# Edge-softmax phase of the first graph layer: how the exponential weights travel from the transposed PSUM tile to the weighting multiply

A Trainium2 kernel in raw Bass, reviewed for correctness before it was run.

## The reference

~~~python
import numpy as np
import jax
import jax.numpy as jnp
def _softmax(x, axis=-1):
    return jax.nn.softmax(x, axis=axis)
def _gelu(x):
    return jax.nn.gelu(x, approximate=True)
def _silu(x):
    return jax.nn.silu(x)
def _sigmoid(x):
    return jax.nn.sigmoid(x)
def _layernorm(x, axis=-1, eps=1e-05):
    m = jnp.mean(x, axis=axis, keepdims=True)
    v = jnp.var(x, axis=axis, keepdims=True)
    return (x - m) / jnp.sqrt(v + eps)
def _scatter_add(tgt, idx, src, axis=0):
    return tgt.at[idx].add(src)
def _segment_sum(src, seg, n):
    return jax.ops.segment_sum(src, seg, n)
kernel_name = 'mk_gnn_ffn_d2_gnn_r64_708143'
def setup_inputs(seed: int=0):
    np.random.seed(seed)
    _w = jnp.asarray
    def _rec_inputs():
        import jax
        import jax.numpy as jnp
        _gk = jax.random.key(seed)
        x = -8.776e-05 + 1 * jax.random.normal(jax.random.fold_in(_gk, 1), (10000, 512), jnp.float32)
        _s = jax.random.randint(jax.random.fold_in(_gk, 2), (2500,), 0, 10000, jnp.int32)
        _d = jax.random.randint(jax.random.fold_in(_gk, 3), (2500,), 0, 10000, jnp.int32)
        _loop = jnp.arange(10000, dtype=jnp.int32)
        src = jnp.concatenate([_s, _d, _loop])
        dst = jnp.concatenate([_d, _s, _loop])
        _o = jnp.argsort(dst, stable=True)
        src = src[_o]
        dst = dst[_o]
        return (x, src, dst)
    x, src, dst = _rec_inputs()
    def _L0_gnn_setup():
        import jax, jax.numpy as jnp
        import numpy as np
        N, E, D, H = (10000, 2500, 512, 8)
        C = D // H
        key = jax.random.key(seed)
        ks = jax.random.split(key, 5)
        x = jax.random.normal(ks[0], (N, D), dtype=jnp.float32)
        edge_index = jax.random.randint(ks[1], (2, E), 0, N, dtype=jnp.int64 if jax.config.jax_enable_x64 else jnp.int32)
        scale = 1.0 / np.sqrt(D).astype(np.float32)
        W_l = jax.random.normal(ks[2], (D, D), dtype=jnp.float32) * scale
        W_r = jax.random.normal(ks[3], (D, D), dtype=jnp.float32) * scale
        att = jax.random.normal(ks[4], (H, C), dtype=jnp.float32) * np.float32(1.0 / np.sqrt(C))
        bias = jnp.zeros((D,), dtype=jnp.float32)
        return {'x': x, 'edge_index': edge_index, 'W_l': W_l, 'W_r': W_r, 'att': att, 'bias': bias}
    _L0_gnn_all = _L0_gnn_setup()
    _L0_gnn_in = {k: v for k, v in _L0_gnn_all.items() if k in ('W_l', 'W_r', 'att', 'bias')}
    del _L0_gnn_all
    def _L0_ffn_setup():
        import jax, jax.numpy as jnp
        import numpy as np
        B, S, D = (8, 64, 512)
        H = 32
        O = 512
        E = 8
        TOP_K = 1
        key = jax.random.key(seed)
        ks = jax.random.split(key, 8)
        sc = 0.02
        return {'x': jax.random.normal(ks[0], (B, S, D), dtype=jnp.float32), 'Wr': jax.random.normal(ks[1], (D, E), dtype=jnp.float32) * sc, 'br': jnp.zeros((E,), dtype=jnp.float32), 'W1': jax.random.normal(ks[2], (E, D, H), dtype=jnp.float32) * sc, 'b1': jnp.zeros((E, H), dtype=jnp.float32), 'W2': jax.random.normal(ks[3], (E, H, O), dtype=jnp.float32) * sc, 'b2': jnp.zeros((E, O), dtype=jnp.float32)}
    _L0_ffn_all = _L0_ffn_setup()
    _L0_ffn_in = {k: v for k, v in _L0_ffn_all.items() if k in ('Wr', 'br', 'W1', 'b1', 'W2', 'b2')}
    del _L0_ffn_all
    def _L1_gnn_setup():
        import jax, jax.numpy as jnp
        import numpy as np
        N_NODES = 50000
        N_EDGES = 6250
        IN_DIM = 512
        OUT_DIM = 512
        key = jax.random.key(seed)
        k1, k2, k3, k4 = jax.random.split(key, 4)
        x = jax.random.normal(k1, (N_NODES, IN_DIM), dtype=jnp.float32)
        edge_index = jax.random.randint(k2, (2, N_EDGES), 0, N_NODES, dtype=jnp.int64)
        W = jax.random.normal(k3, (OUT_DIM, IN_DIM), dtype=jnp.float32) / np.sqrt(IN_DIM)
        b = jax.random.normal(k4, (OUT_DIM,), dtype=jnp.float32) * 0.01
        return {'x': x, 'edge_index': edge_index, 'W': W, 'b': b}
    _L1_gnn_all = _L1_gnn_setup()
    _L1_gnn_in = {k: v for k, v in _L1_gnn_all.items() if k in ('W', 'b')}
    del _L1_gnn_all
    def _L1_ffn_setup():
        import jax, jax.numpy as jnp
        import numpy as np
        K_ACTIVE = 2
        CAP_FACTOR = 4
        def _route(x, hash_proj, k):
            logits = jnp.einsum('td,hde->hte', x, hash_proj)
            cand = jnp.argmax(logits, axis=-1)
            scores = jnp.take_along_axis(logits, cand[..., None], axis=-1)[..., 0]
            cand_t = cand.T
            scores_t = scores.T
            top_s, top_i = jax.lax.top_k(scores_t, k)
            sel = jnp.take_along_axis(cand_t, top_i, axis=1)
            return sel
        def _moe(x, sel, W1, W2):
            T, d = x.shape
            E = W1.shape[0]
            k = sel.shape[1]
            C = CAP_FACTOR * T * k // E
            se = sel.reshape(-1)
            oh = jax.nn.one_hot(se, E, dtype=jnp.int32)
            pos = jnp.take_along_axis(jnp.cumsum(oh, axis=0) - 1, se[:, None], axis=1)[:, 0]
            keep = pos < C
            posc = jnp.where(keep, pos, 0)
            xr = jnp.repeat(x, k, axis=0)
            xr = jnp.where(keep[:, None], xr, 0.0)
            buf = jnp.zeros((E, C, d), x.dtype).at[se, posc].add(xr)
            h = jax.nn.gelu(jnp.einsum('ecd,edf->ecf', buf, W1), approximate=False)
            y = jnp.einsum('ecf,efd->ecd', h, W2)
            out = y[se, posc] * keep[:, None].astype(x.dtype)
            return out.reshape(T, k, d)
        key = jax.random.key(seed)
        k1, k2, k3, k4 = jax.random.split(key, 4)
        B, S, D, F, E, H = (4, 32, 512, 32, 64, 4)
        hidden_states = jax.random.normal(k1, (B, S, D), dtype=jnp.float32)
        hash_proj = jax.random.normal(k2, (H, D, E), dtype=jnp.float32)
        W1 = jax.random.normal(k3, (E, D, F), dtype=jnp.float32) * (1.0 / np.sqrt(D))
        W2 = jax.random.normal(k4, (E, F, D), dtype=jnp.float32) * (1.0 / np.sqrt(F))
        return {'hidden_states': hidden_states, 'hash_proj': hash_proj, 'W1': W1, 'W2': W2}
    _L1_ffn_all = _L1_ffn_setup()
    _L1_ffn_in = {k: v for k, v in _L1_ffn_all.items() if k in ('hash_proj', 'W1', 'W2')}
    del _L1_ffn_all
    return {'x': x, 'src': src, 'dst': dst, 'L0_gnn_W_l': _L0_gnn_in['W_l'], 'L0_gnn_W_r': _L0_gnn_in['W_r'], 'L0_gnn_att': _L0_gnn_in['att'], 'L0_gnn_bias': _L0_gnn_in['bias'], 'L0_ffn_Wr': _L0_ffn_in['Wr'], 'L0_ffn_br': _L0_ffn_in['br'], 'L0_ffn_W1': _L0_ffn_in['W1'], 'L0_ffn_b1': _L0_ffn_in['b1'], 'L0_ffn_W2': _L0_ffn_in['W2'], 'L0_ffn_b2': _L0_ffn_in['b2'], 'L1_gnn_W': _L1_gnn_in['W'], 'L1_gnn_b': _L1_gnn_in['b'], 'L1_ffn_hash_proj': _L1_ffn_in['hash_proj'], 'L1_ffn_W1': _L1_ffn_in['W1'], 'L1_ffn_W2': _L1_ffn_in['W2']}
def reference(x, src, dst, L0_gnn_W_l, L0_gnn_W_r, L0_gnn_att, L0_gnn_bias, L0_ffn_Wr, L0_ffn_br, L0_ffn_W1, L0_ffn_b1, L0_ffn_W2, L0_ffn_b2, L1_gnn_W, L1_gnn_b, L1_ffn_hash_proj, L1_ffn_W1, L1_ffn_W2):
    import jax
    import jax.numpy as jnp
    def _L0_gnn_ref(x, edge_index, W_l, W_r, att, bias):
        import jax, jax.numpy as jnp
        import numpy as np
        N, E, D, H = (10000, 2500, 512, 8)
        C = D // H
        n = x.shape[0]
        self_idx = jnp.arange(n, dtype=edge_index.dtype)
        src = jnp.concatenate([edge_index[0], self_idx])
        dst = jnp.concatenate([edge_index[1], self_idx])
        x_l = (x @ W_l).reshape(n, H, C)
        x_r = (x @ W_r).reshape(n, H, C)
        m = jax.nn.leaky_relu(x_l[src] + x_r[dst], negative_slope=0.2)
        alpha = jnp.einsum('ehc,hc->eh', m, att)
        amax = jax.lax.stop_gradient(jax.ops.segment_max(alpha, dst, num_segments=n))
        ea = jnp.exp(alpha - amax[dst])
        denom = jax.ops.segment_sum(ea, dst, num_segments=n)
        w = ea / jnp.maximum(denom[dst], 1e-16)
        out = jax.ops.segment_sum(w[:, :, None] * x_l[src], dst, num_segments=n)
        out = out.reshape(n, H * C) + bias
        return jax.nn.elu(out) + x
    def _L0_ffn_ref(x, Wr, br, W1, b1, W2, b2):
        import jax, jax.numpy as jnp
        import numpy as np
        B, S, D = (8, 64, 512)
        H = 32
        O = 512
        E = 8
        TOP_K = 1
        b, s, d = x.shape
        xf = x.reshape(-1, d)
        router_logits = xf @ Wr + br
        topk_logits, topk_idx = jax.lax.top_k(router_logits, TOP_K)
        topk_gates = jax.nn.softmax(topk_logits, axis=1)
        out = jnp.zeros((xf.shape[0], O), dtype=x.dtype)
        for k in range(TOP_K):
            idx_k = topk_idx[:, k]
            gate_k = topk_gates[:, k:k + 1]
            for e in range(E):
                h = jax.nn.relu(xf @ W1[e] + b1[e])
                oe = h @ W2[e] + b2[e]
                mask = (idx_k == e)[:, None]
                out = out + jnp.where(mask, gate_k * oe, 0.0)
        return out.reshape(b, s, O)
    def _L1_gnn_ref(x, edge_index, W, b):
        import jax, jax.numpy as jnp
        import numpy as np
        N_NODES = 50000
        N_EDGES = 6250
        IN_DIM = 512
        OUT_DIM = 512
        n = x.shape[0]
        loops = jnp.arange(n, dtype=edge_index.dtype)
        row = jnp.concatenate([edge_index[0], loops])
        col = jnp.concatenate([edge_index[1], loops])
        deg = jax.ops.segment_sum(jnp.ones(row.shape[0], dtype=x.dtype), row, num_segments=n)
        dis = jax.lax.rsqrt(deg)
        norm = dis[row] * dis[col]
        h = x @ W.T + b
        out = jax.ops.segment_sum(norm[:, None] * h[row], col, num_segments=n)
        return jax.nn.relu(out)
    def _L1_ffn_ref(hidden_states, hash_proj, W1, W2):
        import jax, jax.numpy as jnp
        import numpy as np
        K_ACTIVE = 2
        CAP_FACTOR = 4
        def _route(x, hash_proj, k):
            logits = jnp.einsum('td,hde->hte', x, hash_proj)
            cand = jnp.argmax(logits, axis=-1)
            scores = jnp.take_along_axis(logits, cand[..., None], axis=-1)[..., 0]
            cand_t = cand.T
            scores_t = scores.T
            top_s, top_i = jax.lax.top_k(scores_t, k)
            sel = jnp.take_along_axis(cand_t, top_i, axis=1)
            return sel
        def _moe(x, sel, W1, W2):
            T, d = x.shape
            E = W1.shape[0]
            k = sel.shape[1]
            C = CAP_FACTOR * T * k // E
            se = sel.reshape(-1)
            oh = jax.nn.one_hot(se, E, dtype=jnp.int32)
            pos = jnp.take_along_axis(jnp.cumsum(oh, axis=0) - 1, se[:, None], axis=1)[:, 0]
            keep = pos < C
            posc = jnp.where(keep, pos, 0)
            xr = jnp.repeat(x, k, axis=0)
            xr = jnp.where(keep[:, None], xr, 0.0)
            buf = jnp.zeros((E, C, d), x.dtype).at[se, posc].add(xr)
            h = jax.nn.gelu(jnp.einsum('ecd,edf->ecf', buf, W1), approximate=False)
            y = jnp.einsum('ecf,efd->ecd', h, W2)
            out = y[se, posc] * keep[:, None].astype(x.dtype)
            return out.reshape(T, k, d)
        B, S, D = hidden_states.shape
        x = hidden_states.reshape(B * S, D)
        sel = _route(x, hash_proj, K_ACTIVE)
        expert_outputs = _moe(x, sel, W1, W2)
        out = expert_outputs.mean(axis=1)
        return out.reshape(B, S, D)
    edge_index = jnp.stack([src, dst])
    x = x + _L0_gnn_ref(_layernorm(x, axis=-1), edge_index, L0_gnn_W_l, L0_gnn_W_r, L0_gnn_att, L0_gnn_bias)
    x = x + _L0_ffn_ref(_layernorm(x, axis=-1)[None], L0_ffn_Wr, L0_ffn_br, L0_ffn_W1, L0_ffn_b1, L0_ffn_W2, L0_ffn_b2)[0]
    x = x + _L1_gnn_ref(_layernorm(x, axis=-1), edge_index, L1_gnn_W, L1_gnn_b)
    x = x + _L1_ffn_ref(_layernorm(x, axis=-1)[None], L1_ffn_hash_proj, L1_ffn_W1, L1_ffn_W2)[0]
    return x
_drawn_inputs = setup_inputs
def setup_inputs(seed=0):
    import zlib
    import numpy as np
    out = dict(_drawn_inputs(seed))
    spreads = {'L0_gnn_bias': (0.0, 0.1),
     'L0_ffn_br': (0.0, 0.1),
     'L0_ffn_b1': (0.0, 0.382),
     'L0_ffn_b2': (0.0, 0.1)}
    factors = {'L1_gnn_b': 3.787}
    for name, (base, spread) in spreads.items():
        noise = np.random.default_rng([zlib.crc32(name.encode()), seed]).standard_normal(out[name].shape)
        drawn = base * np.exp(spread * noise) if base else spread * noise
        out[name] = jnp.asarray(drawn.astype(out[name].dtype))
    for name, factor in factors.items():
        out[name] = (out[name] * factor).astype(out[name].dtype)
    return out
~~~

## The kernel before

This version passed the check below.

Parts that the change does not touch are left out, as marked.

~~~python
import numpy as np
from contextlib import ExitStack
import concourse.bass as bass
from concourse import mybir
from concourse.alu_op_type import AluOpType as ALU
ACT = mybir.ActivationFunctionType
F32 = mybir.dt.float32
BF16 = mybir.dt.bfloat16
I32 = mybir.dt.int32
U32 = mybir.dt.uint32
AX = mybir.AxisListType
P = 128
N, D = 10000, 512
E = 15000
H, C = 8, 64
DK = D // P
NT = -(-N // P)
NP = NT * P
TAIL = N - (NT - 1) * P
CE = C + 1
XE = H * CE
AW = XE + H
EP, EC = 120, E // 120
ET = -(-E // P)
EQ = -(-ET // 4)
FL = EP * P
NONE = ET * P
NE, FH = 8, 32
FC = NE * FH
ME, MH, MF = 64, 4, 32
MC = ME * MF
CAP = 4 * N * 2 // ME
SLOTS = -(-CAP // P)
WR = 6
LISTED = (2 * N + ME * (P - 1)) // P
DROPPED = 200000.0
SKIP = 20000.0
BIG = 1.0e30
EPS = 1e-5
SLOPE = 0.2
# ... lines 41 to 51 left out
def gnn_ffn(nc, x, xTt, src, dst, Wl, Wr, att, gbias, Wc0, b1c, W2e, b2e, WT, bG, hashp, M1, M2, out):
    ctx = ExitStack()
    with ctx:
        def sb(name, shape, dt=F32, on=None):
            return (on or ctx).enter_context(nc.sbuf_tensor(name, shape, dt))
        phase = []
        def sem(name):
            phase.append(nc.alloc_semaphore(name=name))
# ... lines 60 to 65 left out
        def sems(name, n):
            return [sem(f"{name}{i}") for i in range(n)]
        psum = ctx.enter_context(nc.psum_tensor("psum", [P, 8, 512], F32))
        bank = [psum[:, i, :] for i in range(8)]
        pair = [psum[:, 4 + 2 * i:6 + 2 * i, 0:XE // 2] for i in range(2)]
        XL = nc.dram_tensor("xl_rows", [NP, D], F32).ap()
        XR = nc.dram_tensor("xr_rows", [NP, D], F32).ap()
        XX = nc.dram_tensor("residual_rows", [NP, D], F32).ap()
        EO = nc.dram_tensor("edge_sums0", [NONE + 16, AW], F32).ap()
        X2 = nc.dram_tensor("x2_rows", [NP, D], F32).ap()
        GR = nc.dram_tensor("gcn_rows", [NP, D], F32).ap()
        EO2 = nc.dram_tensor("edge_sums1", [NONE + 16, D], F32).ap()
        FD = nc.dram_tensor("flat_dst", [FL + P], F32).ap()
        FS = nc.dram_tensor("flat_src", [FL + P], F32).ap()
        RRR = nc.dram_tensor("window_resets", [EP, 2 * P], F32).ap()
# ... lines 81 to 115 left out
        w_att, w_proj, w_rest = (nc.alloc_semaphore(name=n) for n in ("w_att", "w_proj", "w_rest"))
        w_wl, w_wr = sem("w_wl"), sem("w_wr")
        def mm4(ps, lhs, rhs):
            for k in range(DK):
# ... lines 120 to 193 left out
        (a_cs, a_cw, a_bn, a_mv, a_ve, a_rs, a_nm, a_sc, a_mm, a_xl, a_xr, a_m, a_lr, a_la, a_al, a_dis, a_aw,
         a_cp, a_sc2, a_re, a_lr2, a_so, a_ni, a_ab, a_xb) = (
            sem("a_" + n) for n in ("cs cw bn mv ve rs nm sc mm xl xr m lr la al dis aw cp sc2 re lr2 so ni ab xb").split())
        (c_pool, c_id, c_int, c_ef, c_pad, c_flat, c_win, c_ne, c_rr, c_tab, c_len, c_dg, c_dgm, c_mk, c_mkt, c_tr,
         c_kd, c_idx, c_st, h_oh, h_mm, h_deg) = (
            sem("i_" + n) for n in ("pool id int ef pad flat win ne rr tab len dg dgm mk mkt tr kd idx st oh mm deg").split())
        EG = -(-EC // 4)
        def counted_in(t):
# ... lines 202 to 453 left out
                        dve.wait_ge(a_st[s], 16 * (t // 4))
                        dve.wait_ge(a_sr[s], 16 * (t // 4))
                        dve.wait_ge(a_m, t - 3)
                    nc.vector.scalar_tensor_tensor(xl[:, s, :], bank[2 + h], rs[:, s, :], gb_b[:],
                                                   ALU.mult, ALU.add).then_inc(a_xl, 1)
                    nc.vector.scalar_tensor_tensor(xr[:, s, :], bank[4 + h], rs[:, s, :], gb_b[:],
                                                   ALU.mult, ALU.subtract).then_inc(a_xr, 1)
                def add(t):
                    s, h = t % 4, t % 2
                    dve.wait_ge(a_xl, t + 1)
                    dve.wait_ge(a_xr, t + 1)
                    if t >= 2:
                        dve.wait_ge(a_la, t - 1)
                    nc.vector.tensor_tensor(mm[:, h, :], xl[:, s, :], xr[:, s, :], ALU.add)\
                        .then_inc(a_m, 1)
                def leaky(t):
                    h = t % 2
                    dve.wait_ge(a_m, t + 1)
                    nc.vector.scalar_tensor_tensor(mm[:, h, :], mm[:, h, :], SLOPE, mm[:, h, :],
                                                   ALU.mult, ALU.max).then_inc(a_lr, 1)
                def logit(t):
                    dve.wait_ge(a_la, t + 1)
                    nc.vector.tensor_reduce(selfa[:, t, :], heads(la[:, t % 2, :]), AX.X, ALU.add).then_inc(a_al, 1)
                def centred(t):
                    if t == 0:
                        centre(wl, 6, 1)
                        centre(wr, 7, 2)
                tiles_in_turn(NT, ((0, stats), (1, centred), (2, evac_r), (0, gather_stats), (2, add), (0, onehots),
                                   (4, logit), (2, leaky), (3, tables), (0, counted), (0, block_att)))
                dve.wait_ge(a_al, NT)
                dve.wait_ge(a_ab, 4 * DK)
                dve.wait_ge(c_kd, 2)
                dve.wait_ge(a_ni, 1)
            @block.tensor
            def _(pe):
                pe.wait_ge(c_id, 1)
                for w, b, loaded in ((wl, 6, w_wl), (wr, 7, w_wr)):
                    pe.wait_ge(loaded, 16)
                    for k in range(DK):
                        last = nc.tensor.matmul(bank[b], ones[:], w[:, k, :], start=(k == 0), stop=(k == DK - 1))
                    last.then_inc(a_cs, 1)
                def project(t):
                    h = t % 2
                    pe.wait_ge(a_lt[t % 4], 16 * (t // 4 + 1))
                    if t >= 2:
                        pe.wait_ge(a_xl, t - 1)
                        pe.wait_ge(a_xr, t - 1)
                    if t == 0:
                        pe.wait_ge(a_cw, 1)
                    mm4(bank[2 + h], xT[:, t % 4, :, :], wl)
                    if t == 0:
                        pe.wait_ge(a_cw, 2)
                    mm4(bank[4 + h], xT[:, t % 4, :, :], wr).then_inc(a_mm, 1)
                def count(t):
                    q = counted_in(t)
                    if q is None:
                        return
                    pe.wait_ge(h_oh, q + 1)
                    if q == 0:
                        pe.wait_ge(c_mk, 1)
                    to = bank[1][:, P:P + NT] if q % 2 == 0 else bank[0][:, 0:NT]
                    for c in columns(q):
                        last = nc.tensor.matmul(to, ohl[:, q % 4, c % 4, :], ohh[:, q % 4, c % 4, :], start=(c == 0),
                                                stop=(c == EC - 1), skip_group_check=True)
                    last.then_inc(h_mm, 1)
                def tables(t):
                    if t == 7:
                        pe.wait_ge(c_dg, 1)
                        nc.tensor.matmul(bank[1][:, 0:EP], ones[0:EP, :], dgf[:], start=True, stop=True).then_inc(c_dgm, 1)
                        for a, rows in enumerate((win[:, 1, 0:P], win[:, 0, 0:P])):
                            last = nc.tensor.transpose(bank[6][:, a * EP:(a + 1) * EP], rows, ident[0:EP, 0:EP])
                        last.then_inc(c_tr, 1)
                    if t == 9:
                        pe.wait_ge(c_mk, 1)
                        nc.tensor.transpose(bank[7][:, 0:P], mk[:], ident[:]).then_inc(c_mkt, 1)
                    if t == 74:
                        pe.wait_ge(h_deg, 1)
                        pe.wait_ge(c_kd, 2)
                        pe.wait_ge(c_idx, 1)
                        nc.tensor.matmul(bank[6][:, 0:NT], upto[:], cin[:], start=True, stop=True)
                        nc.tensor.matmul(bank[7][:, 0:NT], ones[:], cin[:], start=True, stop=True).then_inc(a_cp, 1)
                tiles_in_turn(NT, ((0, project), (1, count), (0, tables)))
        end_phase(pa)
        ml = sb("ml", [P, AW])
        mg = sb("mg", [P, AW])
        pb = ExitStack()
        gl = sb("gl", [P, 16, D], F32, pb)
        gr = sb("gr", [P, 8, D], F32, pb)
        md = sb("md", [P, 2, 4, P], F32, pb)
        rst = sb("rst", [P, 2, 2 * P], F32, pb)
        me = sb("me", [P, 4, D], F32, pb)
        mT = sb("mT", [P, 8, DK, P], F32, pb)
        mR = sb("mR", [P, 8, DK, P], F32, pb)
        pf = sb("pf", [P, 2, P], F32, pb)
        mx = sb("mx", [P, 2, P], F32, pb)
        dd = sb("dd", [P, 2, P], F32, pb)
        ea = sb("ea", [P, 2, P], F32, pb)
        sm = sb("sm", [P, 2, 4, P], F32, pb)
        vv = sb("vv", [P, 8, XE], F32, pb)
        wt = sb("wt", [P, 2, 4, H], F32, pb)
        eo = sb("eo", [P, 2, 4, AW], F32, pb)
        b_gl, b_gr = sems("b_gl", 16), sems("b_gr", 8)
        b_md, b_rs, b_st = sems("b_md", 2), sems("b_rs", 2), sems("b_st", 2)
        (b_m, b_t, b_mT, b_at, b_pf, b_mx, b_d, b_e, b_et, b_wt, b_wo, b_mo, b_S, b_v, b_s, b_r, b_0) = (
            sem("b_" + n) for n in "m t mT at pf mx d e et wt wo mo S v s r 0".split())
        def quad(u):
            return range(4 * u, min(4 * u + 4, ET)) if 0 <= u < EQ else ()
        with nc.Block() as block:
            @block.sync
            def _(sp):
                def tables(u):
                    h = u % 2
                    if u >= 2:
                        sp.wait_ge(b_S, u - 1)
                    sp.dma_start(md[:, h, :, :].rearrange("p j c -> p (j c)"),
                                 FD[4 * u * P:4 * (u + 1) * P].partition_broadcast(P)).then_inc(b_md[h], 16)
                    if u >= 2:
                        sp.wait_ge(b_mx, u - 1)
                    sp.dma_start(rst[:, h, :], bass.AP(RRR.tensor, 4 * u * 2 * P, [[2 * P, 4], [0, P // 4], [1, 2 * P]]))\
                        .then_inc(b_rs[h], 16)
                def store(u):
                    ws = quad(u)
                    sp.wait_ge(b_r, ws[-1] + 1)
                    sp.wait_ge(b_mo, u + 1)
                    sp.dma_start(EO[ws[0] * P:(ws[-1] + 1) * P, :].rearrange("(j p) c -> p j c", p=P),
                                 eo[:, u % 2, 0:len(ws), :]).then_inc(b_st[u % 2], 16)
                for u in range(EQ + 2):
                    if u < EQ:
                        tables(u)
                    if u >= 2:
                        store(u - 2)
                for k in range(2):
                    sp.wait_ge(b_st[k], 16 * len(range(k, EQ, 2)))
            @block.gpsimd
            def _(pool):
                for w in range(ET):
                    if w >= 16:
                        pool.wait_ge(b_v, w - 15)
                    pool.indirect_dma_start(gl[:, w % 16, :], None, XL, bass.IndirectOffsetOnAxis(idx[:, 0, w:w + 1], 0),
                                            bounds_check=NP - 1, oob_is_err=False).then_inc(b_gl[w % 16], 16)
                    if w >= 8:
                        pool.wait_ge(b_m, w - 7)
                    pool.indirect_dma_start(gr[:, w % 8, :], None, XR, bass.IndirectOffsetOnAxis(idx[:, 1, w:w + 1], 0),
                                            bounds_check=NP - 1, oob_is_err=False).then_inc(b_gr[w % 8], 16)
            @block.vector
            def _(dve):
                nc.vector.memset(ml[:], 0.0).then_inc(b_0, 1)
                nc.vector.memset(mg[:], 0.0).then_inc(b_0, 1)
                def both(w):
                    dve.wait_ge(b_gl[w % 16], 16 * (w // 16 + 1))
                    dve.wait_ge(b_gr[w % 8], 16 * (w // 8 + 1))
                    if w >= 4:
                        dve.wait_ge(b_t, w - 3)
                    nc.vector.tensor_tensor(me[:, w % 4, :], gl[:, w % 16, :], gr[:, w % 8, :], ALU.add).then_inc(b_m, 1)
                def prefix(u):
                    h = u % 2
                    dve.wait_ge(b_rs[h], 16 * (u // 2 + 1))
                    dve.wait_ge(b_at, u + 1)
                    nc.vector.tensor_tensor_scan(pf[:, h, :], rst[:, h, 0:P], bank[2 + h][:, 0:P], 0.0,
                                                 ALU.add, ALU.max).then_inc(b_pf, 1)
                def maxima(u):
                    h = u % 2
                    dve.wait_ge(b_pf, u + 1)
                    if u >= 2:
                        dve.wait_ge(b_et, u - 1)
                    nc.vector.tensor_tensor_scan(mx[:, h, ::-1], rst[:, h, 2 * P - 1:P - 1:-1], pf[:, h, ::-1], 0.0,
                                                 ALU.add, ALU.max).then_inc(b_mx, 1)
                def below(u):
                    h = u % 2
                    dve.wait_ge(b_mx, u + 1)
                    if u >= 2:
                        dve.wait_ge(b_e, u - 1)
                    nc.vector.tensor_tensor(dd[:, h, :], bank[2 + h][:, 0:P], mx[:, h, :], ALU.subtract).then_inc(b_d, 1)
                def same_run(u):
                    h = u % 2
                    dve.wait_ge(b_md[h], 16 * (u // 2 + 1))
                    if u >= 2:
                        dve.wait_ge(b_s, 4 * (u - 1))
                    nc.vector.tensor_tensor(sm[:, h, :, :], md[:, h, :, :],
                                            kd[:, 4 * u:4 * u + 4].unsqueeze(2).to_broadcast([P, 4, P]),
                                            ALU.is_equal).then_inc(b_S, 1)
                def weigh(w):
                    u, j = w // 4, w % 4
                    dve.wait_ge(b_wt, u + 1)
                    if w >= 8:
                        dve.wait_ge(b_s, w - 7)
                    nc.vector.tensor_tensor(heads(vv[:, w % 8, :], CE)[:, :, 0:C], heads(gl[:, w % 16, :]),
                                            wt[:, u % 2, j, :].unsqueeze(2).to_broadcast([P, H, C]),
                                            ALU.mult).then_inc(b_v, 1)
                for u in range(EQ + 2):
                    ws, mid, old = quad(u), u - 1 if 1 <= u <= EQ else None, quad(u - 2)
                    for k in range(4):
                        for w in ws[k:k + 1]:
                            both(w)
                        if k == 1 and mid is not None:
                            prefix(mid)
                        if k == 2 and mid is not None:
                            below(mid)
                        for w in old[k:k + 1]:
                            weigh(w)
                        if k == 0 and mid is not None:
                            same_run(mid)
                        if k == 1 and mid is not None:
                            maxima(mid)
                dve.wait_ge(b_0, 2)
            @block.tensor
            def _(pe):
                def turn(w):
                    pe.wait_ge(b_m, w + 1)
                    if w >= 2:
                        pe.wait_ge(b_mT, w - 1)
                    tr4(bank[w % 2], me[:, w % 4, :]).then_inc(b_t, 1)
                def logits(u):
                    pe.wait_ge(b_mT, quad(u)[-1] + 1)
                    if u >= 2:
                        pe.wait_ge(b_mo, u - 1)
                    for a, rows in enumerate((mT, mR)):
                        for k in range(DK):
                            for w in quad(u):
                                j = w % 4
                                last = nc.tensor.matmul(bank[2 + u % 2][32 * j:32 * j + 32, 0:P], attw[:, a, k, :],
                                                        rows[:, w % 8, k, :], start=(a == 0 and k == 0),
                                                        stop=(a == 1 and k == DK - 1))
                    last.then_inc(b_at, 1)
                def weights(u):
                    h = u % 2
                    pe.wait_ge(b_e, u + 1)
                    nc.tensor.transpose(bank[2 + h][:, P:2 * P], ea[:, h, :], ident[:])
                    nc.tensor.transpose(bank[2 + h][:, 2 * P:3 * P], mx[:, h, :], ident[:]).then_inc(b_et, 1)
                def sums(w):
                    u, j = w // 4, w % 4
                    pe.wait_ge(b_S, u + 1)
                    pe.wait_ge(b_v, w + 1)
                    pe.wait_ge(b_wo, u + 1)
                    if w >= 2:
                        pe.wait_ge(b_r, w - 1)
                    for a in range(2):
                        last = nc.tensor.matmul(pair[w % 2][:, a, :], sm[:, u % 2, j, :],
                                                vv[:, w % 8, a * XE // 2:(a + 1) * XE // 2], start=True, stop=True)
                    last.then_inc(b_s, 1)
                for u in range(EQ + 2):
                    ws, mid, old = quad(u), u - 1 if 1 <= u <= EQ else None, quad(u - 2)
                    if mid is not None:
                        logits(mid)
                    for k in range(4):
                        for w in ws[k:k + 1]:
                            turn(w)
                        if k == 3 and mid is not None:
                            weights(mid)
                        for w in old[k:k + 1]:
                            sums(w)
            @block.scalar
            def _(act):
                def turned(w):
                    act.wait_ge(b_t, w + 1)
                    if w >= 8:
                        act.wait_ge(b_at, w // 4 - 1)
                    act.activation(mR[:, w % 8, :, :].rearrange("p k n -> p (k n)"), bank[w % 2], ACT.Relu)
                    act.activation(mT[:, w % 8, :, :].rearrange("p k n -> p (k n)"), bank[w % 2], ACT.Copy)\
                        .then_inc(b_mT, 1)
                def expo(u):
                    h = u % 2
                    act.wait_ge(b_d, u + 1)
                    if u >= 2:
                        act.wait_ge(b_et, u - 1)
                    act.activation(ea[:, h, :], dd[:, h, :], ACT.Exp).then_inc(b_e, 1)
                def of_heads(a):
                    return a.rearrange("p (j m) -> p j m", j=4)[:, :, 0:H]
                def largest(u):
                    h = u % 2
                    act.wait_ge(b_et, u + 1)
                    if u >= 2:
                        act.wait_ge(b_v, 4 * (u - 1))
                    act.activation(wt[:, h, :, :], of_heads(bank[2 + h][:, P:2 * P]), ACT.Copy).then_inc(b_wt, 1)
                    if u >= 2:
                        act.wait_ge(b_s, 4 * (u - 1))
                    act.activation(vv[:, 4 * h:4 * h + 4, :].rearrange("p j (h c) -> p j h c", h=H)[:, :, :, C],
                                   of_heads(bank[2 + h][:, P:2 * P]), ACT.Copy).then_inc(b_wo, 1)
                    if u >= 2:
                        act.wait_ge(b_st[h], 16 * (u // 2))
                    act.activation(eo[:, h, :, XE:AW], of_heads(bank[2 + h][:, 2 * P:3 * P]), ACT.Copy).then_inc(b_mo, 1)
                def results(w):
                    u, j = w // 4, w % 4
                    act.wait_ge(b_s, w + 1)
                    act.activation(eo[:, u % 2, j, 0:XE].rearrange("p (a c) -> p a c", a=2), pair[w % 2], ACT.Copy)\
                        .then_inc(b_r, 1)
                for u in range(EQ + 2):
                    ws, mid, old = quad(u), u - 1 if 1 <= u <= EQ else None, quad(u - 2)
                    for k in range(4):
                        for w in ws[k:k + 1]:
                            turned(w)
                        if k == 3 and mid is not None:
                            expo(mid)
                        for w in old[k:k + 1]:
                            results(w)
                    if mid is not None:
                        largest(mid)
        pm = ExitStack()
        mdg = sb("mdg", [P, H, P], F32, pm)
        mxm = sb("mxm", [P, H, P], F32, pm)
        mgt = sb("mgt", [P, H, P], F32, pm)
        mmx = sb("mmx", [P, 2, H], F32, pm)
        mfo = sb("mfo", [P, H], F32, pm)
        (m_cs, m_cc, m_ld, m_dg, m_x, m_ad, m_c, m_e, m_t, m_ev, m_s, m_f, m_st) = (
            sem("m_" + n) for n in "cs cc ld dg x ad c e t ev s f st".split())
        with nc.Block() as block:
            @block.gpsimd
            def _(pool):
                for k in range(2):
                    pool.wait_ge(b_st[k], 16 * len(range(k, EQ, 2)))
                pool.indirect_dma_start(ml[:], None, EO, bass.IndirectOffsetOnAxis(mrow[:, 1:2], 0),
                                        bounds_check=ET * P - 1, oob_is_err=False).then_inc(m_ld, 16)
                pool.indirect_dma_start(mg[:], None, EO, bass.IndirectOffsetOnAxis(mrow[:, 0:1], 0),
                                        bounds_check=ET * P - 1, oob_is_err=False).then_inc(m_ld, 16)
                pool.wait_ge(m_f, 3)
                pool.indirect_dma_start(EO, bass.IndirectOffsetOnAxis(mrow[:, 0:1], 0), mg[:], None,
                                        bounds_check=ET * P - 1, oob_is_err=False).then_inc(m_st, 16)
                pool.wait_ge(m_st, 16)
            @block.vector
            def _(dve):
                dve.wait_ge(m_cs, 1)
                nc.vector.scalar_tensor_tensor(wc[:], bank[7][:, 0:FC + NE].unsqueeze(1).to_broadcast([P, DK, FC + NE]),
                                               -1.0 / D, wc[:], ALU.mult, ALU.add).then_inc(m_cc, 1)
                dve.wait_ge(m_cc, 1)
                dve.wait_ge(m_ld, 32)
                for a in range(2):
                    own = slice(4 * a, 4 * a + 4)
                    nc.vector.tensor_tensor(mdg[:, own, :], ident[:].unsqueeze(1).to_broadcast([P, 4, P]),
                                            ml[:, XE + 4 * a:XE + 4 * a + 4].unsqueeze(2).to_broadcast([P, 4, P]), ALU.mult)\
                        .then_inc(m_dg, 1)
                for a in range(2):
                    dve.wait_ge(m_x, a + 1)
                    nc.vector.tensor_tensor(mxm[:, 4 * a:4 * a + 4, :], bank[a].rearrange("p (h v) -> p h v", h=4),
                                            mkn[:].unsqueeze(1).to_broadcast([P, 4, P]), ALU.add).then_inc(m_ad, 1)
                for a in range(2):
                    dve.wait_ge(m_ad, a + 1)
                    nc.vector.tensor_reduce(mmx[:, 0, 4 * a:4 * a + 4], mxm[:, 4 * a:4 * a + 4, :], AX.X, ALU.max)\
                        .then_inc(m_c, 1)
                dve.wait_ge(m_c, 2)
                nc.vector.tensor_tensor(mmx[:, 1, :], mmx[:, 0, :], mg[:, XE:AW], ALU.max).then_inc(m_c, 1)
                dve.wait_ge(m_c, 3)
                for a in range(2):
                    own = slice(4 * a, 4 * a + 4)
                    nc.vector.tensor_tensor(mxm[:, own, :], mxm[:, own, :],
                                            mmx[:, 1, own].unsqueeze(2).to_broadcast([P, 4, P]), ALU.subtract).then_inc(m_c, 1)
                nc.vector.tensor_tensor(mfo[:], mg[:, XE:AW], mmx[:, 1, :], ALU.subtract).then_inc(m_c, 1)
                dve.wait_ge(m_e, 3)
                nc.vector.tensor_tensor(heads(mg[:, 0:XE], CE), heads(mg[:, 0:XE], CE),
                                        mfo[:].unsqueeze(2).to_broadcast([P, H, CE]), ALU.mult).then_inc(m_f, 1)
                dve.wait_ge(m_c, 6)
                nc.vector.tensor_copy(mg[:, XE:AW], mmx[:, 1, :]).then_inc(m_f, 1)
                dve.wait_ge(m_f, 2)
                dve.wait_ge(m_s, 1)
                nc.vector.tensor_tensor(mg[:, 0:XE].rearrange("p (a c) -> p a c", a=2),
                                        mg[:, 0:XE].rearrange("p (a c) -> p a c", a=2), pair[0], ALU.add)\
                    .then_inc(m_f, 1)
            @block.tensor
            def _(pe):
                pe.wait_ge(b_r, ET)
                pe.wait_ge(b_mo, EQ)
                for k in range(DK):
                    last = nc.tensor.matmul(bank[7][:, 0:FC + NE], ones[:], wc[:, k, :], start=(k == 0), stop=(k == DK - 1))
                last.then_inc(m_cs, 1)
                for a in range(2):
                    pe.wait_ge(m_dg, a + 1)
                    nc.tensor.matmul(bank[a], ones[:], mdg[:, 4 * a:4 * a + 4, :].rearrange("p h v -> p (h v)"),
                                     start=True, stop=True).then_inc(m_x, 1)
                for a in range(2):
                    pe.wait_ge(m_e, a + 1)
                    for h in range(4):
                        last = nc.tensor.transpose(bank[2 + a][:, h * P:(h + 1) * P], mxm[:, 4 * a + h, :], ident[:])
                    last.then_inc(m_t, 1)
                for a in range(2):
# ... lines 827 to 832 left out
            def _(act):
# ... lines 834 to 839 left out
                for a in range(2):
                    act.wait_ge(m_t, a + 1)
                    act.activation(mgt[:, 4 * a:4 * a + 4, :].rearrange("p h v -> p (h v)"), bank[2 + a], ACT.Copy)\
                        .then_inc(m_ev, 1)
        pm.close()
        end_phase(pb)
        pc = ExitStack()
        ai = sb("ai", [P, 12, AW], F32, pc)
# ... lines 848 to 875 left out
        (c_mn, c_df, c_f, c_s, c_den, c_rd, c_w, c_ta, c_ts, c_o, c_ex, c_xq, c_x1, c_nm, c_sq, c_ve, c_rs,
         c_tr1, c_x1T, c_up, c_hb, c_m8, c_i8, c_ix, c_oh, c_hm, c_trh, c_hT, c_dn, c_x2, c_nm2, c_sq2, c_ve2, c_rs2,
         c_sc, c_gs, c_b2) = (
            sem("c_" + n) for n in ("mn df f s den rd w ta ts o ex xq x1 nm sq ve rs tr1 x1T up hb m8 i8 ix oh hm "
                                    "trh hT dn x2 nm2 sq2 ve2 rs2 sc gs b2").split())
        NG4 = -(-NT // 4)
        def last4(b):
# ... lines 883 to 897 left out
        with nc.Block() as block:
# ... lines 899 to 1153 left out
            def _(act):
# ... lines 1155 to 1169 left out
                def copy1(t):
                    act.wait_ge(c_tr1, t + 1)
                    if t >= 2:
                        act.wait_ge(c_up, t - 1)
                    act.activation(x1T[:, t % 2, :, :].rearrange("p k n -> p (k n)"), bank[4 * (t % 2)], ACT.Copy)\
                        .then_inc(c_x1T, 1)
                def spread1(t):
# ... lines 1177 to 1183 left out
                def copy_h(t):
                    h = t % 2
                    act.wait_ge(c_trh, t + 1)
                    if t >= 2:
                        act.wait_ge(c_dn, t - 1)
                    act.activation(hT[:, h, :, :].rearrange("p k n -> p (k n)"), bank[2 + 4 * h][:, 0:FC], ACT.Copy)
                    act.activation(hTb[:, h, :], bank[2 + 4 * h][:, FC:FC + P], ACT.Copy).then_inc(c_hT, 1)
                def spread2(t):
                    act.wait_ge(c_nm2, t // 4 + 1)
# ... lines 1193 to 1214 left out
        d_md, d_S, d_s, d_out, d_ws, d_hs, d_wc, d_0 = (
            sem("d_" + n) for n in ("md", "S", "s", "out", "ws", "hs", "wc", "0"))
        with nc.Block() as block:
            @block.sync
# ... lines 1219 to 1288 left out
            def _(act):
                for w in range(ET):
# ... lines 1291 to 1293 left out
                    act.wait_ge(d_s, w + 1)
                    act.activation(go[:, u % 3, j, :], bank[j], ACT.Copy).then_inc(d_out, 1)
        n_ld, n_s, n_f, n_st = (sem("n_" + n) for n in "ld s f st".split())
        with nc.Block() as block:
            @block.gpsimd
# ... lines 1299 to 1320 left out
        X3 = nc.dram_tensor("x3_rows", [NP, D], F32).ap()
        XN3 = nc.dram_tensor("n3_rows", [NP, D], F32).ap()
        IDX = nc.dram_tensor("slot_tokens", [(ME * SLOTS + LISTED), P], I32).ap()
        IDXF = IDX.rearrange("r (p o) -> (r p) o", o=1)
# ... lines 1325 to 1377 left out
        idf = sb("idf", [P, 2, P], F32, pe_)
        g_c = sem("g_c")
        g_ld, g_t, g_tr, g_rw, g_rw2 = (sem(n) for n in ("g_ld", "g_t", "g_tr", "g_rw", "g_rw2"))
        e_ld, e_lx, e_le, e_s3, e_sn, e_id = (
            sems("e_" + n, k) for n, k in (("ld", 4), ("lx", 8), ("le", 8), ("s3", 8), ("sn", 4), ("id", 1)))
        (e_co, e_lo, e_0, e_y, e_try, e_yT, e_g, e_z, e_r, e_x3, e_nm, e_sq, e_ve, e_rs, e_n3, e_tr, e_nT, e_lg, e_lc, e_m8, e_i8,
         e_cd, e_ab, e_ti, e_at, e_rk, e_pk, e_sl, e_oh, e_vm, e_os, e_cu, e_pre, e_jk, e_pl, e_tw, e_p2, e_k1,
         e_k2, e_w, e_i, e_is, e_sk, e_tot, e_w1) = (
            sem("e_" + n) for n in ("co lo 0 y try yT g z r x3 nm sq ve rs n3 tr nT lg lc m8 i8 cd ab ti at rk pk sl oh vm os "
                                    "cu pre jk pl tw p2 k1 k2 w i is sk tot w1").split())
        NG4 = -(-NT // 4)
        def members(b):
# ... lines 1390 to 1397 left out
        p_v = [nc.alloc_semaphore(name=f"p_v{s}") for s in range(WR)]
        EARLY = 3
# ... lines 1400 to 1403 left out
        with nc.Block() as block:
# ... lines 1405 to 1753 left out
            def _(act):
                def copy_y(t):
                    act.wait_ge(e_try, t + 1)
                    if t >= 2:
                        act.wait_ge(e_g, t - 1)
                    act.activation(yT[:, t % 2, :, :].rearrange("p k n -> p (k n)"), bank[0], ACT.Copy).then_inc(e_yT, 1)
                def relu(t):
                    h = t % 2
                    act.wait_ge(e_z, t + 1)
                    act.activation(er[:, t % 4, :], er[:, t % 4, :], ACT.Relu, scale=dis[:, t:t + 1]).then_inc(e_r, 1)
                def copy_n(t):
                    act.wait_ge(e_tr, t + 1)
                    if t >= 2:
                        act.wait_ge(e_lg, t - 1)
                    act.activation(x3T[:, t % 2, :, :].rearrange("p k n -> p (k n)"), bank[4], ACT.Copy)\
                        .then_inc(e_nT, 1)
                def copy_logits(t):
                    act.wait_ge(e_lg, t + 1)
                    if t >= 4:
                        act.wait_ge(e_i8, t - 3)
                    act.activation(lg[:, t % 4, :, :].rearrange("p h e -> p (h e)"), bank[6 + t % 2][:, 0:MH * ME], ACT.Copy)\
                        .then_inc(e_lc, 1)
                def spread(t):
# ... lines 1777 to 1796 left out
        YL = nc.dram_tensor("slot_outputs", [LISTED * P + P, D], F32).ap()
# ... lines 1798 to 1810 left out
        p_ld, p_st = sems("p_ld", 8), sems("p_st", 3)
        p_clear, p_cp = sem("p_clear"), sem("p_cp")
        z_eq, z_bs, z_f, z_ix, z_g, z_0, z_st = (sem("z_" + n) for n in "eq bs f ix g 0 st".split())
        p_tr, p_T, p_up, p_h, p_dn, p_ye, p_yo = (sem("p_" + n) for n in "tr T up h dn ye yo".split())
        NG = -(-LISTED // 4)
        def tiles(g):
# ... lines 1817 to 1819 left out
        with nc.Block() as block:
# ... lines 1821 to 1879 left out
            def _(act):
                def weights(g):
                    if g >= WR:
                        act.wait_ge(p_up, g - WR + 1)
                    for t in tiles(g):
                        e = act.value_load(trow[0:1, t + 2 * P:t + 2 * P + 1], min_val=0, max_val=ME - 1)
                        act.activation(we1[:, g % WR, t % 4, :].unsqueeze(1), w1all[:, bass.ds(e, 1), :], ACT.Copy)\
                            .then_inc(p_cp, 1)
                def gelu(g):
# ... lines 1889 to 1893 left out
                def odd_result(t):
# ... lines 1895 to 1897 left out
                    act.wait_ge(p_dn, t + 1)
                    act.activation(yo[:, t % 12, :], bank[4 + t % 4], ACT.Copy).then_inc(p_yo, 1)
                def store(g):
                    n = len(tiles(g))
# ... lines 1902 to 1967 left out
        q_ld, q_x, q_st = sems("q_ld", 3), sems("q_x", 3), sems("q_st", 3)
        q_eq, q_bs, q_f, q_g, q_ix, q_a, q_b = (sem("q_" + n) for n in "eq bs f g ix a b".split())
        with nc.Block() as block:
            @block.sync
# ... lines 1972 to 2046 left out
_INS = ["x", "xTt", "src", "dst", "Wl", "Wr", "att", "gbias", "Wc0", "b1c", "W2e", "b2e", "WT", "bG", "hashp", "M1", "M2"]
def kernel(x, src, dst, L0_gnn_W_l, L0_gnn_W_r, L0_gnn_att, L0_gnn_bias, L0_ffn_Wr, L0_ffn_br, L0_ffn_W1, L0_ffn_b1,
# ... lines 2049 to 2067 left out
    for name in _INS:
        v = np.ascontiguousarray(flat[name])
        arrays["in_" + name] = v
        aps.append(nc.dram_tensor("in_" + name, v.shape, mybir.dt.from_np(v.dtype), kind="ExternalInput").ap())
    out = nc.dram_tensor("out_0", (N, D), F32, kind="ExternalOutput").ap()
# ... lines 2073 to 2076 left out
~~~

## The change

The edge phase transposes the exponentials of four windows into a PSUM bank, and ScalarE used to copy the useful columns into an SBUF tile `wt` that VectorE then multiplied with the gathered rows. This version drops `wt`, its semaphore `b_wt` and that copy, and lets `weigh` take the weights straight from PSUM as a broadcast operand. `weigh` now starts on `b_et`, the transposes' own semaphore. `logits` gains a wait on `b_v` so that the bank is not rewritten before the multiplies have read it. The aim is one ScalarE instruction and one engine hop fewer per group of four windows.

~~~diff
--- before.py
+++ after.py
@@ -549,14 +549,13 @@
         dd = sb("dd", [P, 2, P], F32, pb)
         ea = sb("ea", [P, 2, P], F32, pb)
         sm = sb("sm", [P, 2, 4, P], F32, pb)
         vv = sb("vv", [P, 8, XE], F32, pb)
-        wt = sb("wt", [P, 2, 4, H], F32, pb)
         eo = sb("eo", [P, 2, 4, AW], F32, pb)
         b_gl, b_gr = sems("b_gl", 16), sems("b_gr", 8)
         b_md, b_rs, b_st = sems("b_md", 2), sems("b_rs", 2), sems("b_st", 2)
-        (b_m, b_t, b_mT, b_at, b_pf, b_mx, b_d, b_e, b_et, b_wt, b_wo, b_mo, b_S, b_v, b_s, b_r, b_0) = (
-            sem("b_" + n) for n in "m t mT at pf mx d e et wt wo mo S v s r 0".split())
+        (b_m, b_t, b_mT, b_at, b_pf, b_mx, b_d, b_e, b_et, b_wo, b_mo, b_S, b_v, b_s, b_r, b_0) = (
+            sem("b_" + n) for n in "m t mT at pf mx d e et wo mo S v s r 0".split())
         def quad(u):
             return range(4 * u, min(4 * u + 4, ET)) if 0 <= u < EQ else ()
         with nc.Block() as block:
             @block.sync
@@ -633,13 +632,13 @@
                                             kd[:, 4 * u:4 * u + 4].unsqueeze(2).to_broadcast([P, 4, P]),
                                             ALU.is_equal).then_inc(b_S, 1)
                 def weigh(w):
                     u, j = w // 4, w % 4
-                    dve.wait_ge(b_wt, u + 1)
+                    dve.wait_ge(b_et, u + 1)
                     if w >= 8:
                         dve.wait_ge(b_s, w - 7)
                     nc.vector.tensor_tensor(heads(vv[:, w % 8, :], CE)[:, :, 0:C], heads(gl[:, w % 16, :]),
-                                            wt[:, u % 2, j, :].unsqueeze(2).to_broadcast([P, H, C]),
+                                            bank[2 + u % 2][:, P + 32 * j:P + 32 * j + H].unsqueeze(2).to_broadcast([P, H, C]),
                                             ALU.mult).then_inc(b_v, 1)
                 for u in range(EQ + 2):
                     ws, mid, old = quad(u), u - 1 if 1 <= u <= EQ else None, quad(u - 2)
                     for k in range(4):
@@ -666,8 +665,9 @@
                 def logits(u):
                     pe.wait_ge(b_mT, quad(u)[-1] + 1)
                     if u >= 2:
                         pe.wait_ge(b_mo, u - 1)
+                        pe.wait_ge(b_v, 4 * (u - 1))
                     for a, rows in enumerate((mT, mR)):
                         for k in range(DK):
                             for w in quad(u):
                                 j = w % 4
@@ -721,11 +721,8 @@
                     return a.rearrange("p (j m) -> p j m", j=4)[:, :, 0:H]
                 def largest(u):
                     h = u % 2
                     act.wait_ge(b_et, u + 1)
-                    if u >= 2:
-                        act.wait_ge(b_v, 4 * (u - 1))
-                    act.activation(wt[:, h, :, :], of_heads(bank[2 + h][:, P:2 * P]), ACT.Copy).then_inc(b_wt, 1)
                     if u >= 2:
                         act.wait_ge(b_s, 4 * (u - 1))
                     act.activation(vv[:, 4 * h:4 * h + 4, :].rearrange("p j (h c) -> p j h c", h=H)[:, :, :, C],
                                    of_heads(bank[2 + h][:, P:2 * P]), ACT.Copy).then_inc(b_wo, 1)
~~~

## The check

The check is the build for the chip, then a run in the instruction-level simulator with its race detector on. The run must end, and the outputs must be finite and agree with the reference within bounds. The ways it can end:

A. it passes
B. a data race: two accesses to the same memory (SBUF, PSUM or DRAM) that nothing orders, a PSUM bank conflict among them
C. a semaphore race: a wait that different increments can meet, or an increment or clear that is not ordered with a wait and can change what the wait sees
D. deadlock or hang: instructions wait on each other for ever, whether the build finds the cycle, the simulator stops, or the run times out
E. NaN or inf turns up in an output or on the way
F. wrong values: finite, but they differ from the reference by more than the check allows
G. a read of memory that was never written or still holds another tile's data, or an access out of bounds
H. the build refuses the kernel: no space, an operand or instruction that the hardware rules do not allow, or a check of the builder such as low-precision accumulation
I. the chip stops the program with an error

## The review, before the run

The sizes are ET = 118 windows and EQ = 30 groups; the last group holds two windows. Group `u` uses bank `2 + u % 2`: columns 0:128 hold logits, 128:256 the transposed `ea`, 256:384 the transposed `mx`.

**Rewrite of the bank.** `logits(u)` overwrites the bank of group u-2. Its readers there after the transposes are now ScalarE's two copies and VectorE's four `weigh` multiplies. `pe.wait_ge(b_mo, u - 1)` covers ScalarE, since `b_mo` is its last read. `pe.wait_ge(b_v, 4 * (u - 1))` covers all `weigh` calls through group u-2. The largest target is 112 of 118 increments. Safe.

**Deadlock.** In trip T, TensorE starts with `logits(T-1)` and needs `weigh` of group T-3, which VectorE issues in trip T-1. Those multiplies need `b_et` from TensorE trip T-2 and `b_s` from trip T-3. The `prefix` between them needs `logits(T-2)`, already issued at the start of TensorE trip T-1. `sums` in trip T-1 already waited for the same `b_v` values, so the new wait adds no edge. No cycle.

**Data into `weigh`.** Both transposes are on TensorE, and the second carries `b_et`, so `dve.wait_ge(b_et, u + 1)` orders the read after the write. The slice `P + 32 * j:P + 32 * j + H` selects the columns that `of_heads` selected. Values stay fp32 and unchanged. The last group uses only j = 0 and 1, both freshly written.

**Operand rules.** The multiply has one PSUM input and one SBUF input, which VectorE allows. Both start at partition 0. The `unsqueeze(2).to_broadcast` form was already used on `wt`.

**`vv` and `eo`.** The removed `b_v` wait in `largest` protected only `wt`. Column C of `vv` is still guarded by `b_s`, columns 0:C by `dve.wait_ge(b_s, w - 7)`, and `eo` by `b_st`. `sums` still waits for both `b_v` and `b_wo`.

**Two readers of one bank.** This place deserves the least trust. After `b_et` reaches u+1, ScalarE runs the remaining copies of `largest(u)`, reading `of_heads(bank[2 + h][:, P:2 * P])` and then `of_heads(bank[2 + h][:, 2 * P:3 * P])`. VectorE is released by the same value and reads `bank[2 + u % 2][:, P + 32 * j:...]` in `weigh`. Both touch all 128 partitions of that bank.

No wait orders them. `weigh` does not wait for `b_wo` or `b_mo`, and `largest(u)` has no wait on this group's `b_v`. The `b_s >= w - 7` wait reaches back only to group u-2, and `logits(u+1)`, which `prefix` depends on, needs only `b_mo >= u`, meaning group u-1.

The schedule makes overlap likely. TensorE issues `weights(u)` at k = 3 of trip u+1, ScalarE runs `largest(u)` at the end of trip u+1, and VectorE reaches `weigh(4u)` at k = 0 of trip u+2 after one `both`.

In the old version `weigh` read SBUF. VectorE's `prefix` and `below` came before `b_d`, hence before the transposes and ScalarE's reads, so only one engine read the bank at a time.

The Trainium skill's "PSUM — Partial Sum Buffer" page says that ScalarE and VectorE must not access one bank and quadrant together, two reads included, and that the chip raises a collision error and returns wrong data. Different columns do not help.

If the detector treats only pairs containing a write as conflicting, nothing else found here would fail. Waiting for `b_mo >= u + 1` in `weigh` would close the gap.

Chances: A 0.32, B 0.60, C 0.01, D 0.02, E 0.01, F 0.01, G 0.01, H 0.01, I 0.01.

Forecast: B

## The result

The version failed with a data race.

~~~text
PsumBankConflict: PSUM bank conflict (core 0): Activation READ(psum) and the earlier DVE READ(psum) both use PSUM bank 2, partitions 0-31, and nothing orders them: the earlier instruction is DVE instruction #738 and engine Activation is only synchronized with DVE instructions through #736. Two engines may not access one 2048-byte PSUM bank within the same 32-partition quadrant at the same time, reads included and whether or not their bytes overlap (here partitions 0-127 on DVE and 0-127 on Activation): the bank is one single-ported RAM per partition and the hardware does not arbitrate. On trn2 the NEFF runs to completion and NRT reports TRAINIUM_NC_ERROR_TYPE_PSUM_COLLISION (NRT_EXEC_COMPLETED_WITH_ERR, code 1004), a colliding read can return corrupted data and a colliding Activation or DVE write is mostly dropped; measured for every pairing of a PE write, an Activation read or write and a DVE read or write in one block, clean across quadrants and across banks. Order the two with a semaphore wait, or put them on different banks. (neuron-cc's scheduler fences such pairs, in a pass concourse does not run; Tile serializes the accesses to each PSUM bank.)
Prior Instruction I-6655 : DVE TensorTensor wait:S[b_et]>=1 out=[dt.float32@vv_set:[[4160, 128], [65, 8], [1, 64]]] in=[dt.float32@gl_set:[[8192, 128], [1, 512]], dt.float32@psum_set+1152:[[4096, 128], [1, 8], [0, 64]]] op=AluOpType.mult  update:S[b_v]++1
Current Instruction I-10345 : ACT Activation wait:S[b_et]>=1 out=[dt.float32@vv_set+64:[[4160, 128], [65, 32]]] in=[dt.float32@psum_set+1152:[[4096, 128], [32, 4], [1, 8]], 0, 1, 0] func=ActivationFunctionType.Copy  update:S[b_wo]++1
~~~

## The repair

A later version passed the same check. Against the failing version:

~~~diff
--- before.py
+++ after.py
@@ -627,19 +627,19 @@
                     h = u % 2
                     dve.wait_ge(b_md[h], 16 * (u // 2 + 1))
                     if u >= 2:
                         dve.wait_ge(b_s, 4 * (u - 1))
                     nc.vector.tensor_tensor(sm[:, h, :, :], md[:, h, :, :],
                                             kd[:, 4 * u:4 * u + 4].unsqueeze(2).to_broadcast([P, 4, P]),
                                             ALU.is_equal).then_inc(b_S, 1)
                 def weigh(w):
                     u, j = w // 4, w % 4
-                    dve.wait_ge(b_et, u + 1)
+                    dve.wait_ge(b_mo, u + 1)
                     if w >= 8:
                         dve.wait_ge(b_s, w - 7)
                     nc.vector.tensor_tensor(heads(vv[:, w % 8, :], CE)[:, :, 0:C], heads(gl[:, w % 16, :]),
                                             bank[2 + u % 2][:, P + 32 * j:P + 32 * j + H].unsqueeze(2).to_broadcast([P, H, C]),
                                             ALU.mult).then_inc(b_v, 1)
                 for u in range(EQ + 2):
                     ws, mid, old = quad(u), u - 1 if 1 <= u <= EQ else None, quad(u - 2)
                     for k in range(4):
                         for w in ws[k:k + 1]:
~~~

## Why

The fault is a PSUM bank read by two engines with nothing ordering the reads. Before the change, `weigh` took its weights from the SBUF tile `wt`. After it, `weigh` reads `bank[2 + u % 2][:, P + 32 * j:P + 32 * j + H]`, and its only new guard is `dve.wait_ge(b_et, u + 1)`. ScalarE's `largest(u)` starts on the same value, `act.wait_ge(b_et, u + 1)`, and reads the same bank twice. One copy goes to `vv` and increments `b_wo`; the other goes to `eo` and increments `b_mo`. The transposes therefore release both readers together.

The operands in the message fix the pair. The DVE instruction waits for `b_et` >= 1, so u = 0, and it writes slot 0 of `vv`, so it is `weigh(0)`. Its PSUM offset is 1152 = 2 * 512 + 128, which is bank 2, column P. The Activation instruction also waits for `b_et` >= 1, reads offset 1152 and writes `vv` from offset 64, which is column C. It is the first remaining copy of `largest(0)`.

The reported reach also follows from the code. In VectorE's order `both(7)` ends trip 1, and `both(8)` then `weigh(0)` open trip 2. With `weigh(0)` as #738 and only these instructions counted, `both(8)` is #737 and `both(7)` is #736.

ScalarE runs `turned(7)` before `largest(0)`. That call waits for `turn(7)` through `b_t`, which waits for `both(7)` through `b_m`. ScalarE's knowledge of VectorE stops there, "only synchronized with DVE instructions through #736".

The other direction is open too. `both(8)` needs `b_t` >= 5, hence `turn(4)`, which needs `b_mT` >= 3, hence `turned(2)`. That lies in ScalarE's trip 0, and `largest(0)` ends trip 1. The wait on `b_et` reaches further, because `weights(0)` waits on `b_e`, but that leads to `expo(0)`, which still comes before `largest(0)`. The `b_s` wait in `weigh` is skipped for w < 8.

The repair changes one line: `weigh` now has `dve.wait_ge(b_mo, u + 1)`. In the code shown, `b_mo` comes from ScalarE's last read of the bank for group u. It also implies `b_et`, because `largest(u)` waited for that first. All multiplies of a group now follow both copies.

The bank's next ScalarE read is in `largest(u + 2)`. It follows `logits(u + 2)`, whose wait on `b_v` covers every multiply of group u. The failing version already had that wait, and the repair leaves it alone. Together the two waits separate the readers in both directions, so this is a cure and not a silenced check.

Waiting for `b_wo` alone would leave the `eo` copy unordered against the multiply (not run).

The message reports one conflict. Unordered pairs with the `eo` copy and in later groups follow from the same lines, but no message shows them. Speed is not shown for any version. After the repair VectorE again waits for ScalarE, so the removed engine hop is back, although one copy fewer remains.

## On a chip

Yes, if the two reads overlap in time: the "PSUM — Partial Sum Buffer" page of the Trainium skill reports that a ScalarE read and a VectorE read of one bank and quadrant raise `PSUM_COLLISION` (status 1004), and that colliding readers mostly get wrong data. The tool message gives the same error and says that a colliding read can return corrupted data; this kernel was not run on a chip.

## The review in hindsight

The forecast was right, and for the right reason. The deciding step was to list every reader of the bank after the transposes and ask what orders them: "No wait orders them. `weigh` does not wait for `b_wo` or `b_mo`, and `largest(u)` has no wait on this group's `b_v`." Knowing that two reads also collide, and that "Different columns do not help", turned this from a harmless sharing into a fault. The proposed wait, `b_mo >= u + 1` in `weigh`, is the repair that passed.

Some routes were left unchecked before "No wait orders them". VectorE reaches `weigh` after a `both`, which waits on `b_t`; `turn` in turn waits on `b_mT` from ScalarE. That chain could have ordered the two. For the last multiply of a group up to u = 26, `both(4u + 11)` reaches back through `turn(4u + 7)` to `turned(4u + 5)`, still ahead of `largest(u)`. The wait on `b_et` reaches back through `weights(u)` and `b_e` to `expo(u)`, also ahead of `largest(u)`. The conclusion stands. The doubt about read-read pairs, which held B at 0.60, concerned the detector. The skill page the review cited speaks for the chip; the tool message, with "reads included", settled it for the detector.

## What to carry to other kernels

When an operand moves from an SBUF copy to the PSUM bank itself, the consuming engine gains a new read of that bank. List every TensorE, ScalarE and VectorE access to the bank in the same 32-partition quadrant, reads and other columns included, and find what orders each pair on different engines. Two engines released by one producer's semaphore are not ordered with each other by that semaphore. Make one wait for the other's last access to the bank, and check that the next reuse of the bank waits for both.
